# A change to a kernel

A Trainium2 kernel in raw Bass. Each change is traced through the code before it is run; then its result is given, and at the end why.

## The inputs

The reference program's inputs, by name, type and shape:

~~~text
x: float32 [1250, 512]
src: int32 [40000]
dst: int32 [40000]
edge_type_4: int32 [40000]
L0_gnn_self_W: float32 [512, 512]
L0_gnn_self_b: float32 [512]
L0_gnn_rel_W: float32 [4, 512, 512]
L0_gnn_rel_b: float32 [4, 512]
L0_gnn_ln1_w: float32 [512]
L0_gnn_ln1_b: float32 [512]
L0_gnn_W1: float32 [512, 1024]
L0_gnn_b1: float32 [1024]
L0_gnn_W2: float32 [1024, 512]
L0_gnn_b2: float32 [512]
L0_gnn_ln2_w: float32 [512]
L0_gnn_ln2_b: float32 [512]
L0_mix_Wq: float32 [512, 512]
L0_mix_bq: float32 [512]
L0_mix_Wk: float32 [512, 512]
L0_mix_bk: float32 [512]
L0_mix_Wv: float32 [512, 512]
L0_mix_bv: float32 [512]
L0_mix_Wp: float32 [512, 512]
L0_mix_bp: float32 [512]
L0_ffn_w_gate: float32 [1408, 512]
L0_ffn_w_up: float32 [1408, 512]
L0_ffn_w_down: float32 [512, 1408]
~~~

## The kernel

This version passes the check below. Parts that the changes do not touch are left out, as marked.

~~~python
from contextlib import ExitStack
import numpy as np
import concourse.bass as bass
from concourse import mybir
F32, F32R, F16, I32 = mybir.dt.float32, mybir.dt.float32r, mybir.dt.float16, mybir.dt.int32
ALU, ACT, AX = mybir.AluOpType, mybir.ActivationFunctionType, mybir.AxisListType
EPS = 1e-5
N, D, E, R, HEADS = 1250, 512, 40000, 4, 8
P = 128
T, NT = 10, 125
C = D // P
DH = D // HEADS
FF1, FFN = 2 * D, 1408
K1, KF = FF1 // P, FFN // P
GROUPS_PER_TILE, GW = 4, 32
# ... lines 16 to 18 left out
ROUND, HALF = 10, 5
# ... lines 20 to 24 left out
def program(nc, a, out):
# ... lines 26 to 28 left out
    with top:
        def sem(name):
            return top.enter_context(nc.semaphore(name))
        def tensors(stack):
            return lambda name, shape, dt=F32: stack.enter_context(nc.sbuf_tensor(name, shape, dt))
        bank = [top.enter_context(nc.psum_tensor(f"bank{i}", [P, 512], F32)) for i in range(8)]
        sb = tensors(top)
# ... lines 36 to 38 left out
        st = ExitStack()
        sb = tensors(st)
        ctxbd = sb("ctxbd", [P, 4, P])
        ksumbd = sb("ksumbd", [P, 4, P])
        st.close()
        sb = tensors(top)
# ... lines 45 to 52 left out
        st = ExitStack()
        sb = tensors(st)
        wrawA = [sb(f"wrawA{s}", [P, K1 * P]) for s in range(2)]
        tmpA = [sb(f"tmpA{s}", [P, CHW]) for s in range(2)]
        at = sb("at", [P, CHW])
# ... lines 58 to 64 stand in the diff
        qs = sb("qs", [P, 5, KF])
        low = ExitStack()
        sb = tensors(low)
        xn = sb("xn", [NT, T, D])
        qT = sb("qT", [P, C, N])
        st = ExitStack()
        sb = tensors(st)
        wstage = sb("wstage", [P, 3, C, D])
        ei = sb("ei", [P, 3, EB, P], I32)
# ... lines 74 to 77 left out
        gbi = sb("gbi", [P, G + 1], I32)
        tni = sb("tni", [P, EB], I32)
        tn = sb("tn", [P, EB])
        tnr = sb("tnr", [P, EB])
        ga = sb("ga", [P, G + 1])
        gv = sb("gv", [P, EB, 2, G + 1])
# ... lines 84 to 107 stand in the diff
        idx = sb("idx", [P, 2, HALF], I32)
        gb = sb("gb", [P, G + 1])
        bounds = sb("bounds", [1, 2 * (G + 1)], I32)
# ... lines 111 to 117 stand in the diff
        zero16 = sb("zero16", [P, D], F16)
        one16 = sb("one16", [P, 2], F16)
        ones = sb("ones", [P, 2])
# ... lines 121 to 124 left out
        rdeg = sb("rdeg", [NT, 1])
        st6 = sb("st6", [NT, 6])
        mv = sb("mv", [NT, 2])
        sd = sb("sd", [NT, 1])
        rs = sb("rs", [NT, 1])
        st.close()
        st = ExitStack()
        sb = tensors(st)
# ... lines 133 to 135 left out
        sb = tensors(up)
# ... lines 137 to 142 left out
        sb = tensors(st)
# ... lines 144 to 146 left out
        st = ExitStack()
        sb = tensors(st)
# ... lines 149 to 151 left out
        sb = tensors(up)
# ... lines 153 to 156 left out
        wlF.append(sb("wlF1", [P, C * P], F32R))
# ... lines 158 to 163 left out
        sb = tensors(st)
        whD, wlD = [sb("whD0", [P, KF * P], F32R)], [sb("wlD0", [P, KF * P], F32R)]
        outTD = sb("outTD", [P, N])
        whD.append(sb("whD1", [P, KF * P], F32R))
        wlD.append(sb("wlD1", [P, KF * P], F32R))
        wrawD = [wrawD0, sb("wrawD1", [P, KF * P])]
        wqD = [wqD0, sb("wqD1", [P, KF * P])]
        st.close()
# ... lines 172 to 175 left out
        def S(name):
            if name not in s:
                s[name] = sem(name)
            return s[name]
# ... lines 180 to 186 stand in the diff
            var_ready=1, sd_ready=1, x1_ready=1, soft_step=6, tail_step=7)
        def cur(name, i, k=1):
            return PER_TILE[name] * (i + 1) + k
        def prev(name, i):
            return PER_TILE[name] * (i + 1)
        def start_credit(eng, names):
            for n in names:
                eng.sem_inc(S(n), PER_TILE[n])
        def transposes(dst_bank, src_of, n, rows, cols, width):
            for c in range(n):
                last = nc.tensor.transpose(dst_bank[0:cols, c * width:c * width + rows], src_of(c), ident[0:rows, 0:rows])
            return last
        def bview(b, n, w):
            return b[:, 0:n * w].rearrange("p (c w) -> p c w", c=n)
        TS, QK, SPS, AGG, CTX = bank[1], (bank[2], bank[3]), bank[4], bank[5], (bank[6], bank[7])
        TP = bank[0]
        SUMT = (TS, bank[3], TS, TS)
        CNT = bank[0][:, 504:505]
        DEG = bank[0][0:NT, 506:508]
        MARK = bank[0][:, 508:509]
        CREDIT = 4
        PASS_COUNTS = dict(loaded=0) | {k: CREDIT for k in ("whi", "wlo", "mm", "wT", "quant", "outT", "backT", "backed", "used")}
        class Pass:
# ... lines 210 to 226 left out
            def cur(self, what, u, k=None):
                m = self.per[what]
                return u * m + (self.base[what] + (m if k is None else k))
            def prev(self, what, u):
                return u * self.per[what] + self.base[what]
# ... lines 232 to 241 left out
        TB = (bank[6], bank[7])
        XB = bank[3:6]
        MB = ((bank[0], bank[1], bank[2]), (bank[3], bank[4], bank[5]))
# ... lines 245 to 249 left out
        def f32(v):
            return v.bitcast(F32)
# ... lines 252 to 262 left out
        def _(sp):
            xv = x.rearrange("(t p) f -> p t f", p=NT)
            for h in range(2):
                ts = slice(h * T // 2, (h + 1) * T // 2)
                sp.dma_start(xn[0:112, ts, :], xv[0:112, ts, :]).then_inc(S(f"x_loaded{h}"), 16)
                sp.dma_start(xn[112:NT, ts, :], xv[112:NT, ts, :]).then_inc(S(f"x_loaded{h}"), 16)
            sp.wait_ge(S("epad"), 1)
            full = (EB - 1) * P
            rest = E // P - full
            for n, v in enumerate((src, dst, typ)):
                sp.dma_start(ei[:, n, 0:EB - 1, :], v[0:full * P].rearrange("(b t e) -> t b e", t=P, e=P)).then_inc(S("edges_loaded"), 16)
                sp.dma_start(ei[0:rest, n, EB - 1, :], v[full * P:(full + rest) * P].rearrange("(t e) -> t e", e=P)).then_inc(S("edges_loaded"), 16)
                sp.dma_start(ei[rest:rest + 1, n, EB - 1, 0:E % P], v[(full + rest) * P:E].rearrange("(t e) -> t e", t=1)).then_inc(S("edges_loaded"), 16)
            for n, m in enumerate(("q", "k", "v")):
                sp.dma_start(wstage[:, n, :, :], a["L0_mix_W" + m].rearrange("(b p) f -> p b f", p=P)).then_inc(S(f"w{m}_loaded"), 16)
            for n, v in (("bq", "L0_mix_bq"), ("bk", "L0_mix_bk"), ("bv", "L0_mix_bv"),
                         ("self_b", "L0_gnn_self_b"), ("ln1_w", "L0_gnn_ln1_w"), ("ln1_b", "L0_gnn_ln1_b")):
                sp.dma_start(bcast[n][:, :], a[v].rearrange("(o f) -> o f", o=1).broadcast_to([NT, D])).then_inc(S("biases_loaded"), 16)
            for r in range(R):
                sp.dma_start(relb[r * GW:(r + 1) * GW, :], a["L0_gnn_rel_b"][r:r + 1, :].broadcast_to([GW, D])).then_inc(S("biases_loaded"), 16)
            sp.dma_start(selfW[:, :, :], a["L0_gnn_self_W"].rearrange("(c p) f -> p c f", p=P)).then_inc(S("selfW_loaded"), 16)
            sp.dma_start(b1c[:, :], a["L0_gnn_b1"].rearrange("(c p) -> p c", p=P), allow_slow_non_contiguous=True).then_inc(S("biases_loaded"), 16)
            for h in range(2):
                ts = slice(h * T // 2, (h + 1) * T // 2)
                sp.wait_ge(S("xlo_ready"), (h + 1) * T // 2)
                sp.wait_ge(S("xhi_ready"), (h + 1) * T // 2)
                sp.dma_start(xg.rearrange("(t p) f -> p t f", p=NT)[:, ts, :], xgst[:, ts, :]).then_inc(xg_stored[h], 16)
            sp.wait_ge(S("wT_ps"), 3 * C)
            sp.wait_ge(S("bound_int"), 1)
            sp.wait_ge(S("edge_out"), 2)
            sp.wait_ge(S("consts_vec"), N_CONSTS)
            for k in range(2):
                sp.wait_ge(xg_stored[k], 16)
            for r in range(R):
                sp.wait_ge(S("group_done"), cur("group_done", 0, r + 1))
                sp.dma_start(relW[:, r * C:(r + 1) * C, :], a["L0_gnn_rel_W"][r].rearrange("(c p) f -> p c f", p=P)).then_inc(S("relW_loaded"), 16)
            def load(p, u, sl):
                sp.wait_ge(p.s(p.raw_free, sl), p.prev(p.raw_free, u))
# ... lines 301 to 303 left out
                sp.dma_start(dst_ap, p.src(u, sl)).then_inc(p.s("loaded", sl), 16)
            def load_pass(p):
                with sp.Fori(0, p.U) as u:
                    for sl in range(2):
# ... lines 308 to 313 stand in the diff
            sp.wait_ge(S("pair_ready"), W1.U)
            for sl in range(2):
                load(WP, 0, sl)
            for sl in range(2):
                sp.wait_ge(W2.s("wlo", sl), W2.cur("wlo", W2.U - 1))
            sp.dma_start(yx[0:112, :, :], xv[0:112, :, :]).then_inc(S("x_again"), 16)
            sp.dma_start(yx[112:NT, :, :], xv[112:NT, :, :]).then_inc(S("x_again"), 16)
            for sl in range(2):
                sp.wait_ge(W2.s("mm", sl), W2.cur("mm", W2.U - 1))
            for n in bcast2:
                sp.dma_start(bcast2[n][:, :], row("L0_mix_bp" if n == "bp" else "L0_gnn_" + n)).then_inc(S("bias2_loaded"), 16)
# ... lines 325 to 328 left out
            for sl in range(2):
                sp.wait_ge(GU.s("mm", sl), GU.cur("mm", GU.U - 1))
# ... lines 331 to 335 left out
            for o in range(2 * WD.U):
                sp.wait_ge(WD.s("backed", o % 2), WD.cur("backed", o // 2))
                sp.dma_start(ov[0:112, :, o * P:(o + 1) * P], yx[0:112, :, o * P:(o + 1) * P]).then_inc(S("out_stored"), 16)
                sp.dma_start(ov[112:NT, :, o * P:(o + 1) * P], yx[112:NT, :, o * P:(o + 1) * P]).then_inc(S("out_stored"), 16)
            sp.wait_ge(S("out_stored"), 16 * 4 * WD.U)
        @block.gpsimd
        def _(pool):
# ... lines 343 to 349 left out
            nc.gpsimd.iota(gbi[:, 0:G], pattern=[[NT, T], [GW, 4]], base=0, channel_multiplier=0).then_inc(S("consts_iota"), 1)
            nc.gpsimd.memset(gbi[:, G:G + 1], N).then_inc(S("consts_iota"), 1)
            nc.gpsimd.iota(tni[:, :], pattern=[[P, EB]], base=0, channel_multiplier=1).then_inc(S("consts_iota"), 1)
            nc.gpsimd.iota(ikey[:, :], pattern=[[KEY, R], [1, GW]], base=0, channel_multiplier=0).then_inc(S("consts_iota"), 1)
            nc.gpsimd.iota(gmi[:, :, :], pattern=[[-1, 4], [0, GW]], base=0, channel_multiplier=1).then_inc(S("consts_iota"), 1)
# ... lines 355 to 377 left out
            with pool.Fori(0, W1.U) as u:
                for sl in range(2):
                    for ch, (n0, n1) in enumerate(CH):
                        g = (bass.ds(2 * u + sl, 1), slice(n0, n1))
                        pool.wait_ge(S("phi"), 6 * u + (3 * sl + ch + 1))
                        G_.tensor_tensor(gl[:, g[0], g[1]].rearrange("p o n -> p (o n)"), tmpA[(3 * sl + ch) % 2][:, 0:n1 - n0],
                                         f32(gh[:, g[0], g[1]]).rearrange("p o n -> p (o n)"), ALU.subtract).then_inc(S("plo"), 1)
            pool.wait_ge(S("b2_loaded"), 16)
            pool.wait_ge(S("x1c_ps"), T)
            for t in range(T):
                G_.tensor_tensor(xn[:, t, :], xn[:, t, :], b2[:, :], ALU.add).then_inc(S("b2_added"), 1)
            for pr in range(C):
                pool.wait_ge(S("attn_hi"), pr + 1)
                G_.tensor_tensor(x1l[:, pr, :], qT[:, pr, :], f32(x1h[:, pr, :]), ALU.subtract).then_inc(S("attn_lo"), 1)
            pool.wait_ge(S("bias2_loaded"), 48)
            G_.tensor_tensor(bcast2["bp"][:, :], bcast2["bp"][:, :], bcast2["ln2_b"][:, :], ALU.add).then_inc(S("bias_sum"), 1)
            pool.wait_ge(S("bias_sum"), 1)
            def quantised(p, u, sl):
                pool.wait_ge(S("quant_step"), quant_at(p, u, sl, QSTEPS))
                w, wq = p.raw[sl][:, 0:p.K * P], p.q[sl][:, 0:p.K * P]
                G_.tensor_tensor(wq, wq, w, ALU.add).then_inc(p.s("quant", sl), 1)
            for t in range(T):
                pool.wait_ge(S("ln2_scaled"), t + 1)
                G_.tensor_tensor(xn[:, t, :], xn[:, t, :], bcast2["bp"][:, :], ALU.add).then_inc(S("ln2_ready"), 1)
            quantised(GU, 0, 0)
            quantised(GU, 0, 1)
            def gateup(u, last):
                if not last:
# ... lines 406 to 409 left out
                for ch, (n0, n1) in enumerate(CH):
                    pool.wait_ge(S("sil"), 3 * u + (ch + 1))
                    G_.tensor_tensor(hl[:, bass.ds(u, 1), n0:n1].rearrange("p o n -> p (o n)"), sg[ch][:, 0:n1 - n0],
                                     f32(hh[:, bass.ds(u, 1), n0:n1]).rearrange("p o n -> p (o n)"), ALU.subtract).then_inc(S("plo"), 1)
# ... lines 414 to 421 left out
        def _(act):
            start_credit(act, ["xs_ready", "xT_ready", "q_exp", "k_exp", "qT_saved", "S_saved", "ST_saved", "sd_ready"])
            pass_credit(act, ["whi", "outT", "used"])
            act.wait_ge(S("ln0_stats"), T + 1)
# ... lines 426 to 440 stand in the diff
                act.wait_ge(S("var_ready"), cur("var_ready", i))
                nc.scalar.activation(sd[:, :], mv[:, 1:2], ACT.Sqrt, bias=epsc[0:NT, 0:1]).then_inc(S("sd_ready"), 1)
            def tile(i, first):
                def save_S(j):
                    act.wait_ge(S("group_done"), cur("group_done", i, j + 1))
                    if j == 0:
                        act.wait_ge(S("cnt_ready"), prev("cnt_ready", i))
                    nc.scalar.copy(cntb[:, j:j + 1], CNT).then_inc(S("S_saved"), 1)
                    nc.scalar.activation(S_sb[:, j % 2, :], SPS[:, :], ACT.Copy, scale=1.0 / XSCALE).then_inc(S("S_saved"), 1)
                def save_ST(j):
                    act.wait_ge(S("ST_ps"), cur("ST_ps", i, j + 1))
                    nc.scalar.copy(ST[:, :, :, GW * j:GW * (j + 1)],
                                   SUMT[j][:, :].rearrange("p (c t d) -> p c t d", c=C, t=R)).then_inc(S("ST_saved"), 1)
                save_S(0)
# ... lines 455 to 461 stand in the diff
                save_ST(1)
                if not first:
                    tail_sd(i - 1)
                save_S(2)
                act.wait_ge(S("q_shift"), cur("q_shift", i))
                nc.scalar.activation(qf[:, :], qf[:, :], ACT.Exp).then_inc(S("q_exp"), 1)
                act.wait_ge(S("k_shift"), cur("k_shift", i))
# ... lines 469 to 472 left out
                nc.scalar.copy(qT[:, :, bass.ds(i * NT, NT)], bview(TP, C, NT)).then_inc(S("qT_saved"), 1)
# ... lines 474 to 480 left out
            act.wait_ge(S("x1_ready"), cur("x1_ready", T - 1))
            act.wait_ge(S("ctx_bd_ready"), 1)
            act.wait_ge(S("rel_done"), cur("rel_done", T - 1))
            def weights_hi(p, u, sl):
                for ci, (k0, k1) in enumerate(p.chunks):
# ... lines 486 to 491 left out
                    if ci == 0:
                        act.wait_ge(p.s("mm", sl), p.prev("mm", u))
                    nc.scalar.copy(p.h[sl][:, k0 * P:k1 * P], source).then_inc(p.s("whi", sl), 1)
# ... lines 495 to 546 left out
            def attention_hi(u, sl):
# ... lines 548 to 551 left out
                nc.scalar.copy(x1h[:, 2 * u + sl, :], qT[:, 2 * u + sl, :]).then_inc(S("attn_hi"), 1)
# ... lines 553 to 558 left out
            def beside_chain(p, u, sl):
                if p is WP and (u, sl) == (0, 0):
                    act.wait_ge(S("ln2_rs"), 1)
                    for t in range(T):
                        nc.scalar.activation(xn[:, t, :], xn[:, t, :], ACT.Copy, scale=lnrs[:, t:t + 1]).then_inc(S("ln2_scaled"), 1)
            pair_operands(0)
            weights_hi(W1, 0, 0)
            for t in range(T):
                act.wait_ge(S("x1c_ps"), t + 1)
                nc.scalar.copy(x1h[:, :, t * NT:(t + 1) * NT], bview(XB[t % 3], C, NT)).then_inc(S("x1c_hi"), 1)
# ... lines 569 to 573 left out
            for t in range(T):
                act.wait_ge(S("n3c_ps"), t + 1)
                nc.scalar.copy(nh[:, :, t * NT:(t + 1) * NT], bview(XB[t % 3], C, NT)).then_inc(S("n3c_hi"), 1)
# ... lines 577 to 579 left out
        def _(pe):
            pe.sem_inc(S("attn_ps"), 3)
            start_credit(pe, ["xnT_ps", "q_ps", "k_ps", "v_ps", "self_ps", "qT_ps", "ctx_done", "group_done", "ST_ps", "rel_done"])
            pe.sem_inc(S("slots_used"), ROUND)
            pass_credit(pe, ["mm", "wT", "backT"])
            pe.wait_ge(S("consts_iota"), 1)
            def weights_T(n):
                pe.wait_ge(S(f"w{'qkv'[n]}_loaded"), 16)
                for c in range(C):
# ... lines 589 to 597 stand in the diff
            pe.wait_ge(S("bound_val"), N_BOUND)
            W2G = 2 * (G + 1)
# ... lines 600 to 605 stand in the diff
            for b in CTX:
# ... lines 607 to 612 stand in the diff
                for r in range(r0, r1):
                    for c in range(C):
                        nc.tensor.matmul(AGG[0:NT, :], ST[:, c, r, 0:NT], relW[:, r * C + c, :], start=r + c == 0, stop=False)
            def relation_biases(i):
                pe.wait_ge(S("A_ready"), cur("A_ready", i))
                av = A[:, :, :].rearrange("p g d -> p (g d)")[:, 0:NT]
                nc.tensor.matmul(AGG[0:NT, :], av, relb[:, :], start=False, stop=True)
                nc.tensor.matmul(DEG, av, ones[:, :], start=True, stop=True, skip_group_check=True).then_inc(S("rel_done"), 1)
            def tile(i, first):
                def neighbours(j):
                    lo = pe.value_load(bounds[0:1, bass.ds(i * 4 + j, 1)], min_val=0, max_val=ETILES)
                    hi = pe.value_load(bounds[0:1, bass.ds(i * 4 + (j + G + 1), 1)], min_val=0, max_val=ETILES)
                    pe.wait_ge(S("S_saved"), 2 * (i * 4 + j) + 8)
                    nc.tensor.matmul(SPS[:, :], zero16[:, 0:P], zero16[:, :], start=True, stop=False, skip_group_check=True)
# ... lines 627 to 633 stand in the diff
                    with pe.Fori(lo, hi, ROUND) as tb:
                        m = pe.snap(n, min_val=0, max_val=G * 33)
                        for h in range(2):
                            pe.wait_ge(S("oh_ready"), m * 2 + (h + 3))
                            for k in range(HALF):
                                slot = HALF * h + k
                                pe.wait_ge(gathered[slot], m * 16 + 16)
                                nc.tensor.matmul(SPS[:, :], oh[:, h, k, :], ring[:, slot, 0:D], start=False, stop=False, skip_group_check=True)
                                nc.tensor.matmul(SPS[:, :], oh[:, h, k, :], ring[:, slot, D:2 * D], start=False, stop=False, skip_group_check=True)
                                nc.tensor.matmul(CNT, oh[:, h, k, :], one16[:, 0:1], start=False, stop=False,
                                                 skip_group_check=True).then_inc(S("slots_used"), 1)
                        pe.reg_add(n, n, 1)
                    nc.tensor.matmul(MARK, zero16[:, 0:P], zero16[:, 0:1], start=False, stop=True,
                                     skip_group_check=True).then_inc(S("group_done"), 1)
# ... lines 648 to 657 stand in the diff
                neighbours(1)
                pe.wait_ge(S("S_saved"), 2 * (i * 4 + 1) + 10)
                pe.wait_ge(S("xs_ready"), cur("xs_ready", i))
# ... lines 661 to 687 stand in the diff
                    last = nc.tensor.matmul(CTX[pr // 2][:, 130 * (pr % 2):130 * (pr % 2) + 130], kf[:, pr * P:(pr + 1) * P], vf[:, pr, :],
                                            start=False, stop=True, skip_group_check=True)
                last.then_inc(S("ctx_done"), 1)
# ... lines 691 to 696 left out
            with pe.Fori(1, T) as i:
                pe.wait_ge(S("ST_saved"), prev("ST_saved", i))
# ... lines 699 to 702 left out
            def to_columns(name, ready, ch):
                t0 = 0 if ch == 0 else -(-CH[ch - 1][1] // NT)
                t1_ = -(-CH[ch][1] // NT)
                for t in range(t0, t1_):
# ... lines 707 to 710 left out
                    transposes(XB[t % 3], lambda c: xn[:, t, c * P:(c + 1) * P], C, NT, P, NT).then_inc(S(name + "_ps"), 1)
                for part in ("_hi", "_lo"):
                    pe.wait_ge(S(name + part), t1_)
            def weights_T2(p, u, sl, part, before=None):
# ... lines 715 to 719 left out
                for ci, (k0, k1) in list(enumerate(p.chunks))[2 * part:2 * part + 2]:
# ... lines 721 to 733 left out
                    last = transposes(TB[b % 2], lambda c: w[sl][:, (k0 + c) * P:(k0 + c + 1) * P], k1 - k0, P, P, P)
# ... lines 735 to 745 left out
            def products(p, u, sl, before=nothing, amid=nothing, after=nothing):
                for ch, (n0, n1) in enumerate(CH):
# ... lines 748 to 755 left out
                    for kc in range(p.K):
                        ws = slice(kc * P, (kc + 1) * P)
                        for wgt, mov in ((p.h, p.act[0]), (p.h, p.act[1]), (p.l, p.act[0])):
                            last = nc.tensor.matmul(MB[sl][ch][:, 0:w], wgt[sl][:, ws], mov[:, kc, n0:n1],
# ... lines 760 to 767 left out
            def back(p, u, sl, part, weights):
# ... lines 769 to 780 left out
                for q, (t0, t1_) in list(enumerate(BACK))[2 * part:2 * part + 2]:
                    for t in range(t0, t1_):
                        last = nc.tensor.transpose(TB[q % 2][0:NT, (t - t0) * P:(t - t0 + 1) * P],
# ... lines 784 to 817 left out
            def x1_tile_ready(t):
                pe.wait_ge(S("x1_ready"), cur("x1_ready", t))
                if t == 2:
                    pe.wait_ge(S("y_ready"), cur("y_ready", T - 1))
# ... lines 822 to 834 left out
            pe.wait_ge(S("v_biased"), cur("v_biased", T - 1))
# ... lines 836 to 839 left out
            run(GU, (WD, 0, 0), before_gu)
            chain(DOWN, {WD: before_wd})
# ... lines 842 to 848 stand in the diff
            dve.sem_inc(S("attn_full"), 1)
            dve.sem_inc(S("quant_step"), QSTEPS)
# ... lines 851 to 864 left out
            const(V.tensor_copy(gmask[:, :, :], gmi[:, :, :]))
            dve.wait_ge(S("consts_vec"), 7)
            for q in range(4):
                quad = gmask[GW * q:GW * (q + 1), :, :]
                last = V.tensor_scalar(quad, quad, float(GW * q), None, ALU.is_equal)
            const(last)
            dve.wait_ge(S("consts_mem"), 2)
            V.memset(bmask[0:DH, 0:DH], 1.0)
            const(V.memset(bmask[DH:P, DH:P], 1.0))
            V.memset(vf[:, :, P:130], 1.0)
            for t in range(T):
                if t % (T // 2) == 0:
                    dve.wait_ge(S(f"x_loaded{t // (T // 2)}"), 32)
                V.bn_stats(lnst[:, t, :], xn[:, t, :]).then_inc(S("ln0_stats"), 1)
            dve.wait_ge(S("ln0_stats"), T)
            for t in range(T):
                last = V.bn_aggr(lnmv[:, t, :], lnst[:, t, :])
            last.then_inc(S("ln0_stats"), 1)
            dve.wait_ge(S("edges_loaded"), 16 * 9)
            V.scalar_tensor_tensor(ekey[:, :, :], ei[:, 2, :, :], float(KEY), ei[:, 1, :, :], ALU.mult, ALU.add).then_inc(S("edge_prep"), 1)
# ... lines 885 to 894 left out
            bound(V.tensor_scalar(emin[:, :], emin[:, :], 1.0 - GW, None, ALU.add), False)
            bound(V.tensor_scalar(tnr[:, :], tn[:, :], -1.0, 400.0, ALU.mult, ALU.add))
            for b in range(EB):
                bound(V.tensor_scalar(ga[:, :], gb[:, :], emin[:, b:b + 1], None, ALU.is_ge))
                bound(V.scalar_tensor_tensor(ga[:, :], gb[:, :], emax[:, b:b + 1], ga[:, :], ALU.is_le, ALU.mult))
                bound(V.tensor_scalar(gv[:, b, 0, :], ga[:, :], tnr[:, b:b + 1], None, ALU.mult), False)
                bound(V.scalar_tensor_tensor(gv[:, b, 1, :], ga[:, :], tn[:, b:b + 1], ga[:, :], ALU.mult, ALU.add))
# ... lines 902 to 905 left out
            for t in range(T):
                V.tensor_scalar(xn[:, t, :], xn[:, t, :], lnmv[:, t, 0:1], lnrs[:, t:t + 1], ALU.subtract, ALU.mult).then_inc(S("xn_rows"), 1)
            dve.wait_ge(S("edge_T"), 1)
            V.tensor_copy(keyT[:, :], bank[4][:, 0:EB * P]).then_inc(S("edge_out"), 1)
            V.tensor_copy(srcT[:, :], bank[5][:, 0:EB * P]).then_inc(S("edge_out"), 1)
            dve.wait_ge(S("bound_T"), 1)
            V.reduce_max(gm[:, :], bank[6][0:2 * (G + 1), 0:EB * P], AX.X).then_inc(S("bound_max"), 1)
            dve.wait_ge(S("bound_T"), 2)
            V.tensor_scalar(gr[:, :], bank[7][0:1, 0:2 * (G + 1)], -1.0, 400.0, ALU.mult, ALU.add).then_inc(S("bound_row"), 1)
            dve.wait_ge(S("bound_row"), 1)
            V.tensor_scalar(bounds[:, 0:G + 1], gr[:, 0:G + 1], float(ETILES - 1), None, ALU.min)
            V.tensor_copy(bounds[:, G + 1:], bank[7][0:1, G + 1:2 * (G + 1)]).then_inc(S("bound_int"), 1)
            for t in range(T):
# ... lines 919 to 924 stand in the diff
                lo = dve.value_load(bounds[0:1, bass.ds(g, 1)], min_val=0, max_val=ETILES)
                hi = dve.value_load(bounds[0:1, bass.ds(g + (G + 1), 1)], min_val=0, max_val=ETILES)
                m = dve.snap(n, min_val=0, max_val=G * 33)
                dve.wait_ge(S("oh_ready"), m * 2 + 2)
                V.tensor_scalar(iotaG[:, :], iotaK[:, :], gb[:, bass.ds(g, 1)], None, ALU.add).then_inc(S("iotaG_ready"), 1)
                with dve.Fori(lo, hi, ROUND) as tb:
                    m = dve.snap(n, min_val=0, max_val=G * 33)
                    for h in range(2):
                        dve.wait_ge(S("slots_used"), m * ROUND + HALF * (h + 1))
                        dve.wait_ge(S("iotaG_ready"), g + 1)
                        V.tensor_tensor(oh[:, h, :, :], iotaG[:, :].rearrange("p (o c) -> p o c", o=1).broadcast_to([P, HALF, P]),
                                        keyT[:, bass.ds(tb + HALF * h, HALF)].rearrange("p (k o) -> p k o", o=1).broadcast_to([P, HALF, P]),
                                        ALU.is_equal).then_inc(S("oh_ready"), 1)
                    dve.reg_add(n, n, 1)
            dve.wait_ge(S("edge_out"), 2)
            dve.wait_ge(S("bound_int"), 1)
            for k in range(2):
                dve.wait_ge(xg_stored[k], 16)
            dve.wait_ge(S("wT_ps"), 3 * C)
            dve.wait_ge(S("biases_loaded"), 16 * 11)
            onehots(0)
            def heads(v):
                return v[:, :].rearrange("p (h e) -> p h e", h=HEADS)
            def over(v):
                return v[:, :].rearrange("p (h o) -> p h o", o=1).broadcast_to([NT, HEADS, DH])
            def tail(i):
                dve.wait_ge(S("rel_done"), cur("rel_done", i))
                V.tensor_scalar(rdeg[:, :], DEG[:, 0:1], 1.0, None, ALU.max).then_inc(S("tail_step"), 1)
# ... lines 953 to 972 stand in the diff
                    dve.wait_ge(S(name + "_ps"), cur(name + "_ps", i))
                    V.tensor_tensor(z[:, :], b[0:NT, :], bcast["b" + name][:, :], ALU.add).then_inc(S(name + "_biased"), 1)
# ... lines 975 to 977 left out
                    V.tensor_tensor(heads(z), heads(z), over(mx), ALU.subtract).then_inc(S(name + "_shift"), 1)
                def normed(name, z, sm, k):
# ... lines 980 to 984 left out
                    V.tensor_tensor(heads(z), heads(z), over(sm), ALU.mult).then_inc(S(name + "_soft"), 1)
                onehots(i * 4 + 1)
# ... lines 987 to 992 stand in the diff
                dve.wait_ge(S("ctx_done"), prev("ctx_done", i))
                shifted(QK[1], "k", kf, mxk, 2)
                normed("q", qf, smq, 3)
                normed("k", kf, smk, 5)
                onehots(i * 4 + 4)
                dve.wait_ge(S("v_ps"), cur("v_ps", i))
# ... lines 999 to 1004 stand in the diff
                dve.wait_ge(S("S_saved"), cur("S_saved", i, 8))
                V.transpose(cntT[:, :], cntb[:, :]).then_inc(S("cnt_ready"), 1)
                dve.wait_ge(S("cnt_ready"), cur("cnt_ready", i))
                V.tensor_tensor(A[:, :, :], gmask[:, :, :], cntT[:, :].rearrange("p (o d) -> p o d", o=1).broadcast_to([P, 4, GW]),
                                ALU.mult).then_inc(S("A_ready"), 1)
# ... lines 1010 to 1014 left out
            for pr in range(4):
                o = 130 * (pr % 2)
                V.tensor_tensor(ctxbd[:, pr, :], CTX[pr // 2][:, o:o + P], bmask[:, :], ALU.mult)
                last = V.tensor_scalar(ksumbd[:, pr, :], bmask[:, :], CTX[pr // 2][:, o + P:o + P + 1], None, ALU.mult)
            last.then_inc(S("ctx_bd_ready"), 1)
            def columns_lo(name, hi, lo, t):
                dve.wait_ge(S(name + "_hi"), t + 1)
                nodes = slice(t * NT, (t + 1) * NT)
                V.tensor_tensor(lo[:, :, nodes], bview(XB[t % 3], C, NT), f32(hi[:, :, nodes]), ALU.subtract).then_inc(S(name + "_lo"), 1)
            def weights_lo(p, u, sl):
                for ci, (k0, k1) in enumerate(p.chunks):
                    dve.wait_ge(p.s("whi", sl), p.cur("whi", u, ci + 1))
                    source = TB[tb_of(p, sl, ci)][:, 0:(k1 - k0) * P] if p.transposed else p.raw[sl][:, 0:p.K * P]
                    V.tensor_tensor(p.l[sl][:, k0 * P:k1 * P], source, f32(p.h[sl][:, k0 * P:k1 * P]), ALU.subtract).then_inc(p.s("wlo", sl), 1)
            def quantise(p, u, sl):
# ... lines 1030 to 1034 left out
                if not (isinstance(u, int) and u == 0):
                    dve.wait_ge(p.s("wT", sl), p.prev("wT", u))
# ... lines 1037 to 1040 left out
                V.tensor_scalar(qs[:, 1, 0:K], qs[:, 0, 0:K], 1.0 / P, EPS, ALU.mult, ALU.add).then_inc(step, 1)
                dve.wait_ge(step, at_step(2))
                for n, m in enumerate((0.5, -0.5, -1.0)):
                    V.tensor_scalar(qs[:, 2 + n, 0:K], qs[:, 1, 0:K], m, None, ALU.mult).then_inc(step, 1)
                dve.wait_ge(step, at_step(5))
                for k, g in groups:
                    last = V.tensor_scalar(wq[:, g], w[:, g], qs[:, 2, k:k + 1], None, ALU.is_gt)
                last.then_inc(step, 1)
                dve.wait_ge(step, at_step(6))
                for k, g in groups:
                    last = V.scalar_tensor_tensor(wq[:, g], w[:, g], qs[:, 3, k:k + 1], wq[:, g], ALU.is_lt, ALU.subtract)
                last.then_inc(step, 1)
                dve.wait_ge(step, at_step(7))
                for k, g in groups:
                    last = V.scalar_tensor_tensor(wq[:, g], wq[:, g], qs[:, 4, k:k + 1], w[:, g], ALU.mult, ALU.subtract)
# ... lines 1056 to 1196 left out
~~~

## The check

Each version is built for the chip and then run in the instruction-level simulator with its race detector on. The run must end, and the outputs must be finite and agree with the reference within bounds. A version can fail by a data race, a semaphore race, a deadlock, NaN or inf, wrong values, a read of memory that it has not written, or a refusal by the build. The simulator fills memory that was never written with NaN and refuses most reads of bytes that still belong to an earlier tile. The race detector takes semaphore waits and drains, with what follows from them, as order. Queue order serves between TensorE's matmuls and transposes, except in the row-tile case below; on another engine it does not order a compute instruction's write after an earlier compute instruction's read, whatever the distance. It also counts as data races, when nothing orders them, two engines on one PSUM bank and 32-partition quadrant, reads included; two matmuls from different row tiles of one tiling mode into one bank and quadrant; and two Pool instructions in which different Q7 cores both read or both write the same 16 partitions, the cores being counted from each operand's start partition. A wait on an engine's compute instruction covers its earlier compute instructions. Most reads of SBUF or PSUM bytes last written under another tensor's name are refused, padding included.

## Change 1, to the kernel above

~~~diff
--- before.py
+++ after.py
@@ -58,7 +58,9 @@
         b2 = sb("b2", [NT, D])
         st.close()
         st = ExitStack()
-        xgst = tensors(st)("xgst", [NT, T, 2 * D], F16)
+        sb = tensors(st)
+        wqkvl = [sb(f"wqkvl{c}", [P, 3, D], F32R) for c in range(C - 1)]
+        xs = sb("xs", [NT, D])
         st.close()
         sb = tensors(top)
         yx = sb("yx", [NT, T, D])
@@ -84,24 +86,27 @@
         gm = sb("gm", [2 * (G + 1), 1])
         gr = sb("gr", [1, 2 * (G + 1)])
         ikey = sb("ikey", [P, P], I32)
+        gmi = sb("gmi", [P, 4, GW], I32)
+        xgst = sb("xgst", [NT, T, 2 * D], F16)
         st.close()
         st = ExitStack()
         sb = tensors(st)
         ST = sb("ST", [P, C, R, P])
         S_sb = sb("S_sb", [P, 2, D])
         t1 = sb("t1", [NT, D])
-        y1 = sb("y1", [NT, D])
         qf = sb("qf", [NT, D])
         kf = sb("kf", [NT, D])
         relW = sb("relW", [P, R * C, D])
         vf = sb("vf", [NT, 4, 130])
-        wqkv = sb("wqkv", [P, C, 3, D])
+        ring = sb("ring", [P, ROUND, 2 * D], F16)
+        wqkvh = sb("wqkvh", [P, C, 3, D], F32R)
+        wqkvl.append(sb("wqkvl3", [P, 3, D], F32R))
         selfW = sb("selfW", [P, C, D])
-        ring = sb("ring", [P, ROUND, 2 * D], F16)
         bcast = {n: sb("b_" + n, [NT, D]) for n in ("bq", "bk", "bv", "self_b", "ln1_w", "ln1_b")}
         relb = sb("relb", [P, D])
-        xs = sb("xs", [NT, D])
         xT = sb("xT", [P, C, NT])
+        xTh = sb("xTh", [P, C, NT], F32R)
+        xTl = sb("xTl", [P, C, NT], F32R)
         oh = sb("oh", [P, 2, HALF, P], F16)
         keyT = sb("keyT", [P, EB * P])
         srcT = sb("srcT", [P, EB * P], I32)
@@ -111,7 +116,6 @@
         iotaK = sb("iotaK", [P, P])
         iotaG = sb("iotaG", [P, P])
         gmask = sb("gmask", [P, 4, GW])
-        gmi = sb("gmi", [P, 4, GW], I32)
         cntb = sb("cntb", [P, GW])
         cntT = sb("cntT", [P, GW])
         A = sb("A", [P, 4, GW])
@@ -180,7 +184,7 @@
         xg_stored = [S("xg_stored0"), S("xg_stored1")]
         gathered = [S(f"gathered{k}") for k in range(ROUND)]
         PER_TILE = dict(
-            xs_ready=1, xnT_ps=1, xT_ready=1, q_ps=1, k_ps=1, v_ps=1, self_ps=1,
+            xs_ready=1, xnT_ps=1, xT_ready=2, xTl_ready=1, q_ps=1, k_ps=1, v_ps=1, self_ps=1,
             q_biased=1, k_biased=1, v_biased=1, self_added=1, q_shift=1, k_shift=1, q_exp=1, k_exp=1,
             q_soft=1, k_soft=1, qT_ps=1, qT_saved=1, ctx_done=1,
             group_done=4, S_saved=8, ST_ps=4, ST_saved=4, cnt_ready=1, A_ready=1, rel_done=1, y_ready=1,
@@ -308,6 +312,8 @@
                         load(p, u, sl)
             def row(v):
                 return a[v].rearrange("(o f) -> o f", o=1).broadcast_to([NT, D])
+            sp.wait_ge(S("v_ps"), cur("v_ps", T - 1))
+            sp.wait_ge(S("rel_done"), cur("rel_done", T - 2))
             sp.dma_start(b2[:, :], row("L0_gnn_b2")).then_inc(S("b2_loaded"), 16)
             load_pass(W1)
             load_pass(W2)
@@ -426,15 +432,15 @@
             nc.scalar.activation(lnsd[:, :], lnmv[:, :, 1], ACT.Sqrt, bias=epsc[0:NT, 0:1]).then_inc(S("ln0_sd"), 1)
             def save_w(n, c):
                 act.wait_ge(S("wT_ps"), n * C + c + 1)
-                nc.scalar.copy(wqkv[:, c, n, :], bank[(n * C + c) % 4][:, :]).then_inc(S("wT_saved"), 1)
-            for n in range(2):
-                for c in range(C):
-                    save_w(n, c)
+                nc.scalar.copy(wqkvh[:, c, n, :], bank[(n * C + c) % 4][:, :]).then_inc(S("wT_saved"), 1)
+            for c in range(C):
+                save_w(0, c)
             for t in range(T):
                 act.wait_ge(S("xn_rows"), t + 1)
                 nc.scalar.activation(xgst[:, t, 0:D], xn[:, t, :], ACT.Identity, scale=XSCALE).then_inc(S("xhi_ready"), 1)
-            for c in range(C):
-                save_w(2, c)
+            for n in range(1, 3):
+                for c in range(C):
+                    save_w(n, c)
             def copy_rows(t):
                 nc.scalar.copy(xs[:, :], xn[:, bass.ds(t, 1), :].rearrange("p o f -> p (o f)")).then_inc(S("xs_ready"), 1)
             def tail_sd(i):
@@ -455,7 +461,11 @@
                 save_S(1)
                 act.wait_ge(S("xnT_ps"), cur("xnT_ps", i))
                 act.wait_ge(S("self_ps"), prev("self_ps", i))
+                act.wait_ge(S("xTl_ready"), prev("xTl_ready", i))
                 nc.scalar.copy(xT[:, :, :], bview(TP, C, NT)).then_inc(S("xT_ready"), 1)
+                act.wait_ge(S("v_ps"), prev("v_ps", i))
+                act.wait_ge(S("xT_ready"), cur("xT_ready", i, 1))
+                nc.scalar.copy(xTh[:, :, :], xT[:, :, :]).then_inc(S("xT_ready"), 1)
                 if not first:
                     act.wait_ge(S("rel_done"), cur("rel_done", i - 1))
                 save_ST(0)
@@ -589,9 +599,9 @@
                     k = n * C + c
                     if k >= 4:
                         pe.wait_ge(S("wT_saved"), k - 3)
+                        pe.wait_ge(S("wTl_saved"), k - 3)
                     transposes(bank[k % 4], lambda b: wstage[:, n, b, c * P:(c + 1) * P], C, P, P, P).then_inc(S("wT_ps"), 1)
             weights_T(0)
-            weights_T(1)
             pe.wait_ge(S("edge_prep"), 2)
             transposes(bank[4], lambda b: ekey[:, b, :], EB, P, P, P)
             transposes(bank[5], lambda b: esrc[:, b, :], EB, P, P, P).then_inc(S("edge_T"), 1)
@@ -600,6 +610,7 @@
             transposes(bank[6], lambda b: gv[:, b, :, :].rearrange("p a g -> p (a g)"), EB, P, W2G, P).then_inc(S("bound_T"), 1)
             pe.wait_ge(S("bound_max"), 1)
             nc.tensor.transpose(bank[7][0:1, 0:W2G], gm[:, 0:1], ident[0:W2G, 0:W2G]).then_inc(S("bound_T"), 1)
+            weights_T(1)
             weights_T(2)
             pe.wait_ge(S("consts_vec"), N_CONSTS)
             pe.wait_ge(S("bound_int"), 1)
@@ -607,6 +618,7 @@
                 nc.tensor.matmul(b[:, :], zero16[:, 0:P], zero16[:, :], start=True, stop=True, skip_group_check=True)
             pe.wait_ge(S("edge_out"), 2)
             pe.wait_ge(S("wT_saved"), 3 * C)
+            pe.wait_ge(S("wTl_saved"), 3 * C)
             n = pe.alloc_register("agg_round")
             pe.reg_mov(n, 0)
             def relations(i, r0, r1):
@@ -627,7 +639,7 @@
                     if j == 0:
                         pe.wait_ge(S("qT_saved"), prev("qT_saved", i))
                     if j == 2:
-                        pe.wait_ge(S("xT_ready"), cur("xT_ready", i))
+                        pe.wait_ge(S("xT_ready"), cur("xT_ready", i, 1))
                         if not first:
                             pe.wait_ge(S("y_ready"), cur("y_ready", i - 1))
                     nc.tensor.matmul(CNT, zero16[:, 0:P], zero16[:, 0:1], start=True, stop=False, skip_group_check=True)
@@ -648,10 +660,15 @@
                 def sums_T(j):
                     pe.wait_ge(S("S_saved"), 2 * (i * 4 + j) + 10)
                     transposes(SUMT[j], lambda c: S_sb[:, j % 2, c * P:(c + 1) * P], C, P, P, P).then_inc(S("ST_ps"), 1)
-                def project(b, w, name):
+                def project(b, n, name):
                     for c in range(C):
-                        last = nc.tensor.matmul(b[0:NT, :], xT[:, c, :], w(c), start=c == 0, stop=c == C - 1)
+                        for k, (xp, w) in enumerate(((xTh, wqkvh[:, c, n, :]), (xTl, wqkvh[:, c, n, :]), (xTh, wqkvl[c][:, n, :]))):
+                            last = nc.tensor.matmul(b[0:NT, :], xp[:, c, :], w, start=c + k == 0, stop=c == C - 1 and k == 2)
                     last.then_inc(S(name), 1)
+                def project_self(b):
+                    for c in range(C):
+                        last = nc.tensor.matmul(b[0:NT, :], xT[:, c, :], selfW[:, c, :], start=c == 0, stop=c == C - 1)
+                    last.then_inc(S("self_ps"), 1)
                 neighbours(0)
                 if not first:
                     relations(i - 1, 0, R // 2)
@@ -661,27 +678,28 @@
                 transposes(TP, lambda c: xs[:, c * P:(c + 1) * P], C, NT, P, NT).then_inc(S("xnT_ps"), 1)
                 if not first:
                     relations(i - 1, R // 2, R)
-                    pe.wait_ge(S("xT_ready"), cur("xT_ready", i))
+                    pe.wait_ge(S("xT_ready"), cur("xT_ready", i, 1))
                     relation_biases(i - 1)
                 pe.wait_ge(S("ST_saved"), prev("ST_saved", i))
                 sums_T(0)
                 pe.wait_ge(S("self_added"), prev("self_added", i))
                 sums_T(1)
                 neighbours(2)
-                pe.wait_ge(S("xT_ready"), cur("xT_ready", i))
+                pe.wait_ge(S("xT_ready"), cur("xT_ready", i, 2))
+                pe.wait_ge(S("xTl_ready"), cur("xTl_ready", i))
                 pe.wait_ge(S("v_biased"), prev("v_biased", i))
-                project(QK[0], lambda c: wqkv[:, c, 0, :], "q_ps")
+                project(QK[0], 0, "q_ps")
                 pe.wait_ge(S("ST_saved"), cur("ST_saved", i, 2))
-                project(QK[1], lambda c: wqkv[:, c, 1, :], "k_ps")
+                project(QK[1], 1, "k_ps")
                 sums_T(2)
                 neighbours(3)
                 pe.wait_ge(S("q_biased"), cur("q_biased", i))
-                project(QK[0], lambda c: wqkv[:, c, 2, :], "v_ps")
+                project(QK[0], 2, "v_ps")
                 pe.wait_ge(S("q_soft"), cur("q_soft", i))
                 pe.wait_ge(S("S_saved"), 2 * (i * 4 + 3) + 10)
                 transposes(TP, lambda c: qf[:, c * P:(c + 1) * P], C, NT, P, NT).then_inc(S("qT_ps"), 1)
                 pe.wait_ge(S("k_biased"), cur("k_biased", i))
-                project(QK[1], lambda c: selfW[:, c, :], "self_ps")
+                project_self(QK[1])
                 pe.wait_ge(S("k_soft"), cur("k_soft", i))
                 pe.wait_ge(S("v_biased"), cur("v_biased", i))
                 for pr in range(4):
@@ -842,7 +860,7 @@
         @block.vector
         def _(dve):
             V = nc.vector
-            start_credit(dve, ["q_biased", "k_biased", "v_biased", "self_added", "q_shift", "k_shift", "q_soft", "k_soft",
+            start_credit(dve, ["xTl_ready", "q_biased", "k_biased", "v_biased", "self_added", "q_shift", "k_shift", "q_soft", "k_soft",
                                "cnt_ready", "A_ready", "y_ready", "var_ready", "x1_ready", "soft_step", "tail_step"])
             dve.sem_inc(S("oh_ready"), 2)
             dve.sem_inc(S("attn_nd"), 1)
@@ -919,6 +937,11 @@
                 dve.wait_ge(S("xhi_ready"), t + 1)
                 V.scalar_tensor_tensor(xgst[:, t, D:2 * D], xn[:, t, :], XSCALE, xgst[:, t, 0:D],
                                        ALU.mult, ALU.subtract).then_inc(S("xlo_ready"), 1)
+            for n in range(3):
+                for c in range(C):
+                    dve.wait_ge(S("wT_saved"), n * C + c + 1)
+                    V.tensor_tensor(wqkvl[c][:, n, :], bank[(n * C + c) % 4][:, :], f32(wqkvh[:, c, n, :]),
+                                    ALU.subtract).then_inc(S("wTl_saved"), 1)
             n = dve.alloc_register("onehot_round")
             dve.reg_mov(n, 0)
             def onehots(g):
@@ -953,20 +976,20 @@
                 dve.wait_ge(S("tail_step"), cur("tail_step", i, 2))
                 V.reciprocal(rdeg[:, :], rdeg[:, :]).then_inc(S("tail_step"), 1)
                 dve.wait_ge(S("tail_step"), cur("tail_step", i, 3))
-                V.scalar_tensor_tensor(y1[:, :], AGG[0:NT, :], rdeg[:, 0:1], t1[:, :], ALU.mult, ALU.add).then_inc(S("y_ready"), 1)
+                V.scalar_tensor_tensor(t1[:, :], AGG[0:NT, :], rdeg[:, 0:1], t1[:, :], ALU.mult, ALU.add).then_inc(S("y_ready"), 1)
                 dve.wait_ge(S("y_ready"), cur("y_ready", i))
-                V.bn_stats(st6[:, :], y1[:, :]).then_inc(S("tail_step"), 1)
+                V.bn_stats(st6[:, :], t1[:, :]).then_inc(S("tail_step"), 1)
                 dve.wait_ge(S("tail_step"), cur("tail_step", i, 4))
                 dve.sem_inc(S("dve_passed"), 1)
                 V.bn_aggr(mv[:, :], st6[:, :]).then_inc(S("var_ready"), 1)
                 dve.wait_ge(S("sd_ready"), cur("sd_ready", i))
                 V.reciprocal(rs[:, :], sd[:, :]).then_inc(S("tail_step"), 1)
                 dve.wait_ge(S("tail_step"), cur("tail_step", i, 5))
-                V.tensor_scalar(y1[:, :], y1[:, :], mv[:, 0:1], rs[:, 0:1], ALU.subtract, ALU.mult).then_inc(S("tail_step"), 1)
+                V.tensor_scalar(t1[:, :], t1[:, :], mv[:, 0:1], rs[:, 0:1], ALU.subtract, ALU.mult).then_inc(S("tail_step"), 1)
                 dve.wait_ge(S("tail_step"), cur("tail_step", i, 6))
-                V.tensor_tensor(y1[:, :], y1[:, :], bcast["ln1_w"][:, :], ALU.mult).then_inc(S("tail_step"), 1)
+                V.tensor_tensor(t1[:, :], t1[:, :], bcast["ln1_w"][:, :], ALU.mult).then_inc(S("tail_step"), 1)
                 dve.wait_ge(S("tail_step"), cur("tail_step", i, 7))
-                V.tensor_tensor(xn[:, bass.ds(i, 1), :].rearrange("p o f -> p (o f)"), y1[:, :], bcast["ln1_b"][:, :],
+                V.tensor_tensor(xn[:, bass.ds(i, 1), :].rearrange("p o f -> p (o f)"), t1[:, :], bcast["ln1_b"][:, :],
                                 ALU.add).then_inc(S("x1_ready"), 1)
             def tile(i, first):
                 def shifted(b, name, z, mx, k):
@@ -987,6 +1010,9 @@
                 onehots(i * 4 + 2)
                 if not first:
                     tail(i - 1)
+                dve.wait_ge(S("v_ps"), prev("v_ps", i))
+                dve.wait_ge(S("xT_ready"), cur("xT_ready", i, 2))
+                V.tensor_tensor(xTl[:, :, :], xT[:, :, :], f32(xTh[:, :, :]), ALU.subtract).then_inc(S("xTl_ready"), 1)
                 onehots(i * 4 + 3)
                 dve.wait_ge(S("qT_ps"), prev("qT_ps", i))
                 shifted(QK[0], "q", qf, mxq, 1)
@@ -999,6 +1025,8 @@
                 V.tensor_tensor(vf[:, :, 0:P], QK[0][0:NT, :].rearrange("p (a b) -> p a b", a=4),
                                 bcast["bv"][:, :].rearrange("p (a b) -> p a b", a=4), ALU.add).then_inc(S("v_biased"), 1)
                 dve.wait_ge(S("self_ps"), cur("self_ps", i))
+                if not first:
+                    dve.wait_ge(S("x1_ready"), cur("x1_ready", i - 1))
                 V.tensor_tensor(t1[:, :], QK[1][0:NT, :], bcast["self_b"][:, :], ALU.add).then_inc(S("self_added"), 1)
                 dve.wait_ge(S("self_added"), cur("self_added", i))
                 V.tensor_tensor(t1[:, :], t1[:, :], xn[:, bass.ds(i, 1), :].rearrange("p o f -> p (o f)"), ALU.add).then_inc(S("tail_step"), 1)
~~~

### Trace

1. The hunks in order.
 - `xgst` leaves the scope that `yx` later covers; `wqkvl0..2` and `xs` take its place.
 - `gmi` and `xgst` join the end of the staging scope (`wstage`, `ei`, ..., `ikey`).
 - In the next scope `y1`, `xs`, `wqkv` and `gmi` go, `ring` moves up behind `vf`, and `wqkvh`, `wqkvl3`, `xTh`, `xTl` come in.
 - `xT_ready` counts 2 per tile; `xTl_ready` counts 1.
 - SP waits for `v_ps` and `rel_done` before the `b2` load.
 - ACT writes `wqkvh`, saves weight 0 before and weights 1 and 2 after the `xgst` rows, and writes `xTh`.
 - PE waits for `wTl_saved`, moves `weights_T(1)` later, and `project` makes three products per `c`.
 - DVE writes `wqkvl` and `xTl`, and its tail works in `t1`.

2. The scope swap under `yx`. `wqkvl0..2` take 3 x 3 x 512 x 4 = 18432 bytes and `xs` 2048, so 20480, equal to the old `xgst` (10 x 1024 x 2). Most of these bytes also belong to `wrawA`, `tmpA`, `at` and the other names down to `b2`, a scope closed just before. Could `b2` or the first W1 load land on live weights? The last reader of `wqkvl` is `project(QK[0], 2, "v_ps")` of tile 9, and SP now has `sp.wait_ge(S("v_ps"), cur("v_ps", T - 1))` before both. The transposes that read `xs` come earlier on PE, so that wait covers them. `yx` is loaded later still. Closed.

3. The weight split. For k = 4, PE waits for `wT_saved` 1 and `wTl_saved` 1 before rewriting bank 0; for k = 11 it waits for 8 of each, the readers of bank 3 at k = 7. ACT reads a bank first, and DVE reads it only after `wT_saved` k + 1, so the two never read one bank together. Could the order deadlock? DVE reaches its split loop after `xlo_ready`, which needs ACT's rows; ACT needs `xn_rows` and `wT_ps` 1 to 4. `weights_T(0)` has k < 4 and needs no credit, and the edge and bound transposes come before `weights_T(1)`. DVE's `edge_T` and `bound_T` waits are therefore met. Closed.

4. The `xT` counts. `xT_ready` starts at 2. In tile 0 the raw copy gives 3 = `cur(..., 0, 1)`, the `xTh` copy 4 = `cur(..., 0, 2)`. Tile 5 gives 13 and 14, tile 9 gives 21 and 22. `xTl_ready` starts at 1, and `prev` for tile 0 is 1. ACT rewrites `xT` after `self_ps` and `xTl_ready` of the former tile, and `xTh` after `v_ps`; DVE rewrites `xTl` after `v_ps`. Could DVE's wait inside the tile lock with `tail(i - 1)`? That tail needs `rel_done`, which PE gives after `xT_ready` step 1, before `project`, and `sd_ready`, which ACT gives after `save_ST(1)`. PE's `project` needs `xTl_ready` only later. No cycle shows in the printed lines.

5. The `t1` merge. `t1` of tile i is written after `x1_ready` of i - 1, the last reader of the old contents. Each in-place step in the tail follows a `tail_step` or `y_ready` wait. Closed.

6. The staging scope now holds `xgst`. Its offset counted from the scope's base is at least: `wstage` 3 x 4 x 512 x 4 = 24576; `ei` with EB = 3 (313 edge tiles, 128 per block) 4608, making 29184; `gbi` with G = 40, 164; `tni`, `tn`, `tnr` 12 each; `ga` 164; `gv` 984; `gm` 4; `gr` 328; `ikey` 512; `gmi` 512. That is 31888 before padding and before the left-out lines 74 to 77. `xgst` therefore ends at 52368 or later. If `ekey` and `esrc`, two [P, EB, P] tensors of 1536 bytes used by the edge code, stand in those lines, it ends near 55440.

7. The scope opened after `st.close()` starts at the same base: `ST` 8192, `S_sb` to 12288, `t1` to 14336, `qf` to 16384, `kf` to 18432, `relW` (16 x 512 x 4) to 51200, `vf` (4 x 130 x 4 = 2080) to 53280, `ring` to 73760, `wqkvh` to 98336. So `xgst` runs over the upper part of `relW`, at least 51200 to 52368 of `vf`, and perhaps the start of `ring`. Formerly `xgst` was elsewhere and staging ended well below `vf`.

8. `relW` is loaded after both `xg_stored` waits and after `consts_vec`, which covers `gmi`. `ring` holds rows gathered from the stored `xg`; the waits of those gathers are left out. What about `vf`? Its 0:P columns are written per tile by `V.tensor_tensor(vf[:, :, 0:P], ...)`, after `xg_stored` on DVE. Columns 128 and 129 are written only by `V.memset(vf[:, :, P:130], 1.0)`, which stands before the `bn_stats` loop.

9. Order of those bytes. The memset precedes `ln0_stats` and `xn_rows` on DVE. ACT writes `xgst[:, t, 0:D]` after `xn_rows`, and DVE writes the other half after `xhi_ready`. Both are thus ordered after the memset. Pair 0's ones lie at 51200 + 512 = 51712 to 51720, pair 1's at 52232 to 52240: both below 52368, and both above the start of `xgst` unless lines 74 to 77 hold about 19 KB, which would only move the end further over `vf` and the start past part of it. Partitions 0 to 124 coincide. The `xgst` rows of t = 9 fall there, and the ones are gone.

10. The reader. In tile 0 PE does `nc.tensor.matmul(CTX[pr // 2][...], kf[:, pr * P:(pr + 1) * P], vf[:, pr, :], ...)` over all 130 columns. Columns 128 and 129 then hold bytes last written as `xgst`. No printed line writes them again. Waits order every access, so no race precedes this read.

11. Weighing. Space cannot be totalled, since many tensors are left out; the second scope grows by about 5.5 KB. The waits and counts close. The lost ones in `vf` occur on every schedule, at the first context product, and the simulator refuses most reads of bytes last written under another name, this matmul's read of `vf` included. The forecast is a refused read of another tensor's data; without that refusal the key sums would be wrong.

Verdict before the run: it reads memory that it has not written, or goes out of bounds (chance of passing: 6 in 100).

### Result

The version read memory that it had not written, or went out of bounds.

~~~text
RuntimeError: Attempt to read data for sbuf tensor vf (id: 57) accessed memory that's potentially conflicting with
  - xgst (line 33, 
~~~

## Trying a fix

Steps 8 to 10 found it: `vf` (id: 57) is the tensor PE reads, and `xgst` is the name its columns 128 and 129 last carried. The message is cut after `line 33`. The ones must be written after both `xg_stored` waits.

~~~diff
--- before.py
+++ after.py
@@ -890,5 +890,4 @@
             V.memset(bmask[0:DH, 0:DH], 1.0)
             const(V.memset(bmask[DH:P, DH:P], 1.0))
-            V.memset(vf[:, :, P:130], 1.0)
             for t in range(T):
                 if t % (T // 2) == 0:
@@ -966,4 +965,5 @@
             dve.wait_ge(S("wT_ps"), 3 * C)
             dve.wait_ge(S("biases_loaded"), 16 * 11)
+            V.memset(vf[:, :, P:130], 1.0)
             onehots(0)
             def heads(v):
~~~

Before `onehots(0)` DVE has passed both `xg_stored` waits, so the writes and store reads of `xgst` precede the ones. PE's `v_biased` wait covers the earlier memset. No count or tensor size changes. The first failure may hide another, chiefly in `ring`, which may also lie over the end of `xgst` and whose gather waits are left out. A pass is likely. Chance of passing: 80 in 100.

The patched version passed the check.

The pass confirms that ones written behind both `xg_stored` waits and ahead of PE's `v_biased` wait serve the check; the patched version was not run on a chip. The patch cures the fault: the ones now outlast the `xgst` data. It adds no wait and gives up no part of the change. The try's "must be written after both `xg_stored` waits" is stricter than the bytes need: unless lines 74 to 77 and padding hold more than about 9.5 KB, the `xgst` rows under the ones belong to t = 5 to 9, which the store counted by `xg_stored[1]` reads. Whether `ring` overlaps `xgst` stays open, since lines 74 to 77 and the gather waits are left out; the pass shows no fault there.

## Why change 1 failed

Rule: a tensor's one-time write must come after the last use of whatever held its bytes before, and no other tensor may write those bytes until its last read; the checker also refuses most reads of bytes last written under another name. In the passing kernel the early memset was safe because `xgst` lay in another scope, over bytes later used by `yx`.

A chip would be harmed too (not run): by the code's own order, fp16 data would stand where the key sums expect ones.

The trace in hindsight. The forecast was right. Steps 7 to 10 decided it: the addresses of `vf` and `xgst`, the early memset, and the order of the writes. Step 6 left lines 74 to 77 open. Step 9's "The `xgst` rows of t = 9 fall there" holds only if little stands in those lines: at the lower bound t = 9 spans 50320 to 52368, but an end near 55440 puts 51712 in t = 8. The overlap holds either way. The patched version was built with the same tensor sizes, so the space that step 11 could not total sufficed.

To carry over. When a buffer moves into a scope whose bytes a later scope reuses, list every early one-time write to the later scope's tensors, such as a memset of constant columns, and check that each one that shares bytes with the moved buffer comes after that buffer's last use of them.
